# A change to a kernel

A Trainium2 kernel in raw Bass. Each change is traced through the code before it is run; then its result is given, and at the end why.

## The inputs

From the reference program:

~~~python
kernel_name = 'mk_flamingo_gated_d1_seqx_r4_1289a8'
~~~

The reference program's inputs, by name, type and shape:

~~~text
x: float32 [32, 128, 256]
ctx_1024: float32 [32, 128, 256]
g_xattn: float32 [1]
g_ffn: float32 [1]
L0_xattn_w: float32 [1, 1, 256]
L0_xattn_u: float32 [1, 1, 256]
L0_ffn_clip_x: float32 [1]
L0_ffn_clip_down: float32 [1]
L0_ffn_w_gate: float32 [704, 256]
L0_ffn_w_up: float32 [704, 256]
L0_ffn_w_down: float32 [256, 704]
~~~

## The kernel

This version passes the check below. Parts that the changes do not touch are left out, as marked.

~~~python
from contextlib import ExitStack
import concourse.bass as bass
from concourse import mybir
ALU = mybir.AluOpType
ACT = mybir.ActivationFunctionType
AX = mybir.AxisListType
F32 = mybir.dt.float32
BF16 = mybir.dt.bfloat16
I8 = mybir.dt.int8
I16 = mybir.dt.int16
P = 128
QMAX = 127.0
EPS = 1e-5
def wait(engine, semaphore, value):
    if isinstance(value, int) and value <= 0:
        return
    engine.wait_ge(semaphore, value)
def gated_rwkv_ffn(nc, x, ctx_kv, g_xattn, g_ffn, w, u, clip_x, clip_down, w_gate, w_up, w_down, out):
    SEQS, T, C = x.shape
    I = w_gate.shape[0]
    CH = C // P
    GS = 4
    GROUPS = SEQS // GS
    UNIT = GS * T
    GC = GS * C
    TOK = SEQS * T
    KI = I // P
    IR = I - KI * P
    KA = KI + 1
    BT = 1024
    BLOCKS = TOK // BT
    HB = KI * BT + BT // 2
    CK = 8
    CHUNKS = C // CK
    PAIRS = CHUNKS // 2
    CG = C // P
    LAGS = 2 * T - 1
    SLOTS = 6
    MADE = 10, 14, 18
    BATCHES = [0], [1], [2, 3], [4, 5], [6, 7]
    BY_POOL = 1, 1, 1, 2, 2, 2, 2, 2
    BANKS = 6
    HALF = CK * SEQS
    OWN_SEQS = 8
    assert T == P and IR == P // 2 and UNIT == 512 and CH == 2 and 2 * HALF == 512 and CG == 2
    with ExitStack() as stack:
        def sb(name, shape, dt=F32):
            return stack.enter_context(nc.sbuf_tensor(name, shape, dt))
        def sem(name):
            return stack.enter_context(nc.semaphore(name))
        x_all = sb("x_all", [P, SEQS * C])
        z_t = sb("z_t", [P, CH, TOK])
        xq = sb("xq", [P, 2, 2, CH, 512], BF16)
        wgT = sb("wgT", [P, CH, KA * P], BF16)
        wuT = sb("wuT", [P, CH, KA * P], BF16)
        wdT = sb("wdT", [P, KA + 1, C], BF16)
        w_scale = sb("w_scale", [P, 2, KA])
        ident = sb("ident", [P, P])
        ident_b = sb("ident_b", [P, P], BF16)
        ones = sb("ones", [P, P])
        flip = sb("flip", [P, P])
        small = sb("small", [P, 64])
        peaks = sb("peaks", [P, GROUPS])
        h_peaks = sb("h_peaks", [P, BLOCKS * KA])
        down_row = sb("down_row", [P, 2, C])
# ... lines 66 to 69 left out
        WC = KA * C
# ... lines 71 to 79 left out
        def loads_to(n):
            return len([i for i in range(n % SLOTS, n + 1, SLOTS) if i - GROUPS not in MADE])
        def lag_tile(j):
            return ring[(GROUPS + j) % SLOTS].rearrange("p (g t) -> p g t", t=T)
        z_all = hidden[:, 0:SEQS * C]
        z_flat = z_t[:, :, :].rearrange("p h n -> p (h n)")
# ... lines 86 to 102 left out
        def whole_x(b):
            return xq[:, b, :, :, :] if b < 2 else xq_late[b - 2]
        X_BY_POOL = [4, 5, 6, 7]
        def x_int(n):
            return whole_x(n // 2)[:, n % 2, :, :].bitcast(I16)
        def x_normed(n):
            return z_t[:, :, n * 512:(n + 1) * 512]
# ... lines 110 to 115 left out
        lag_dram = nc.dram_tensor("lag_w", [P, CG * LAGS], F32, kind="Internal")
        ps = stack.enter_context(nc.psum_tensor("ps", [P, 8, 512], F32))
        TURN = 6
        def z_bank(g):
            return (2, 6, 0)[g % 3]
        OUTS = BT // 256
        OUT = KI * 256
        CASTS = [(0, 0, 0, 2), (0, 0, 2, 4), (0, 0, 4, KI), (0, 0, KI, KA), (0, 1, 0, KI), (0, 2, 0, KI), (1, 0, KI, KA), (0, 3, 0, KI)] \
            + [c for b in range(1, BLOCKS) for c in ([(b, 0, KI, KA)] if b > 1 else []) + [(b, i, 0, KI) for i in range(OUTS)]]
        QUANTS = [(0, 0, 1, 4, KI), (0, 0, OUTS, KI, KA), (0, 1, 2, 0, KI), (0, 2, 3, 0, KI), (0, 3, 4, 0, KI),
                  (1, 0, 1, 0, KI), (1, 1, 2, 0, KI), (1, 2, 4, 0, KI)] \
            + [q for b in range(2, BLOCKS) for q in [(b, 0, OUTS, KI, KA), (b, 0, 2, 0, KI), (b, 2, 4, 0, KI)]]
        BY_DVE = [0, 1, CASTS.index((1, 0, KI, KA))]
        def kept(b, i, k, end):
            if k == KI:
                return hq[b % 2][:, OUTS * OUT:HB]
            return hq[b % 2][:, i * OUT + k * 256:i * OUT + end * 256]
        def inner(b, i, last, k, end):
            if k == KI:
                return hidden[:, b * HB + KI * BT:(b + 1) * HB]
            return hidden[:, b * HB:b * HB + KI * BT].rearrange("p (k n) -> p k n", n=BT)[:, k:end, i * 256:last * 256]
        def needed(n):
            return 1 + max(m for m, (b, i, k, _) in enumerate(CASTS) if b == n // OUTS and i == n % OUTS or b < n // OUTS
                           or b == n // OUTS and k == KI)
        EVEN = (KA + 1) // 2
        ODD = KA // 2
        SUMS = TOK // (2 * T)
        dve_sums = [15]
        pool_sums = [n for n in range(SUMS) if n not in dve_sums]
        def turned(g):
            return ps[:, 2 * (g % 3):2 * (g % 3) + 2, :].rearrange("p a n -> p (a n)")
        def group(tile, g):
            return tile[:, :, g * GS:(g + 1) * GS]
        names = ["g_x", "g_f", "clx", "cld", "tanh_x", "tanh_f", "sgx", "sgd", "s_x", "inv_x", "s_h", "inv_h",
                 "top", "out_scale"]
        S = {n: small[:, i:i + 1] for i, n in enumerate(names)}
# ... lines 152 to 172 left out
        s = {n: sem(n) for n in (
# ... lines 174 to 182 left out
            "hpeak_done", "h_top_done", "h_topT", "row_ps",
            "inv_done", "h_int", "h_int_own", "hq_done", "pad_set", "diag_done", "row_kept", "down_done", "ffn_done", "sum_done", "dve_sum_done", "out_done")}
        x_in = [sem(f"x_in{g}") for g in range(GROUPS)]
        ring_in = [sem(f"ring_in{i}") for i in range(SLOTS)]
        weights_in = s["gate_in"], s["up_in"], s["down_in"]
# ... lines 188 to 191 left out
        def seqs(tile, first, n):
            return tile[:, first * C:(first + n) * C].rearrange("p (b c) -> p b c", c=C)
        def half_bank(j, q):
            return ps[:, j % BANKS, :].rearrange("p (c q b) -> p q c b", q=2, b=SEQS)[:, q, :, :]
        @block.sync
        def _(sp):
            def load_values(name, src):
                sp.dma_start(S[name], src.rearrange("(a b) -> a b", a=1).broadcast_to([P, 1])) \
                    .then_inc(s[name + "_in"], 16)
            def load_ctx(g):
                if g >= SLOTS:
                    sp.wait_ge(s["ctx_back"], g - SLOTS + 1)
                sp.dma_start(ring[g % SLOTS].rearrange("p (b c) -> p b c", c=C),
                             ctx_v[:, g * GS:(g + 1) * GS, :]).then_inc(ring_in[g % SLOTS], 16)
            def load_x(g):
                sp.dma_start(seqs(x_all, g * GS, GS), x_v[:, g * GS:(g + 1) * GS, :]).then_inc(x_in[g], 16)
            def load_lags(j):
                before = GROUPS + j - SLOTS
                if before < GROUPS:
                    sp.wait_ge(s["ctx_back"], before + 1)
                else:
                    sp.wait_ge(s["ab_done"], before - GROUPS + 1)
                src = bass.AP(lag_dram, j * CK * LAGS, [[1, P], [LAGS, CK], [1, T]])
                sp.dma_start(lag_tile(j), src).then_inc(ring_in[(GROUPS + j) % SLOTS], 16)
            def load_weights(m):
                if m < 2:
# ... lines 218 to 266 left out
        def _(pool):
            nc.gpsimd.iota(lag_row[:, 0:T], [[-1, T]], base=T - 2, channel_multiplier=0,
                           allow_small_or_imprecise_dtypes=True).then_inc(s["lags_set"], 1)
            nc.gpsimd.iota(lag_row[:, T:LAGS], [[1, T - 1]], base=0, channel_multiplier=0,
                           allow_small_or_imprecise_dtypes=True).then_inc(s["lags_set"], 1)
            nc.gpsimd.memset(ones[:, :], 1.0).then_inc(s["ones_set"], 1)
            for i, value in enumerate((-0.5, EPS, -1.0)):
# ... lines 274 to 277 left out
            pool.wait_ge(s["ident_set"], 1)
            nc.gpsimd.tensor_copy(ident_b[:, :], ident[:, :]).then_inc(s["ident_set"], 1)
            pool.wait_ge(s["ident_set"], 2)
            nc.gpsimd.affine_select(out=flip[:, :], in_=ones[:, :], compare_op=ALU.is_equal, fill=0.0, base=1 - P,
                                    pattern=[[1, P]], channel_multiplier=1).then_inc(s["flip_set"], 1)
            def rstd1(g):
                pool.wait_ge(s["mv1_done"], g + 1)
                mean, var = mv1[:, g * GS:(g + 1) * GS, 0], mv1[:, g * GS:(g + 1) * GS, 1]
                nr, mr = nr1[:, g * GS:(g + 1) * GS], mr1[:, g * GS:(g + 1) * GS]
                nc.gpsimd.tensor_tensor(ve1[:, :], var, consts[:, 1, :], ALU.add).then_inc(s["ve1_done"], 1)
                pool.wait_ge(s["ve1_done"], g + 1)
                nc.gpsimd.tensor_tensor(rs1[:, :], ve1[:, :], consts[:, 0, :], ALU.pow).then_inc(s["rs1_done"], 1)
                pool.wait_ge(s["rs1_done"], g + 1)
                nc.gpsimd.tensor_tensor(nr, rs1[:, :], consts[:, 2, :], ALU.mult)
                nc.gpsimd.tensor_tensor(mr, rs1[:, :], mean, ALU.mult).then_inc(s["sc1_done"], 1)
# ... lines 293 to 306 left out
            def own_weights(i):
                j = MADE[i]
                pool.wait_ge(s["u_all_done"], 2)
                wait(pool, s["made"], 2 * i)
                for h in range(2):
                    first = j * CK + h * CK // 2
                    nc.gpsimd.tensor_tensor(own_parts[h].rearrange("p (g t) -> p g t", t=T),
                                            flip[:, :].rearrange("p (o t) -> p o t", o=1).broadcast_to([P, CK // 2, T]),
                                            u_all[:, first:first + CK // 2].rearrange("p (g o) -> p g o", o=1)
                                            .broadcast_to([P, CK // 2, T]), ALU.mult).then_inc(s["own_done"], 1)
            def add_own(i):
                for h in range(2):
                    pool.wait_ge(s["made_exp"], 2 * i + h + 1)
                    pool.wait_ge(s["own_done"], 2 * i + h + 1)
                    part = lag_tile(MADE[i])[:, h * CK // 2:(h + 1) * CK // 2, :]
                    nc.gpsimd.tensor_tensor(part, part, own_parts[h].rearrange("p (g t) -> p g t", t=T),
                                            ALU.add).then_inc(s["made"], 1)
            def residual(m):
                pool.wait_ge(s["mix_done"], 2 * m + 2)
                xs = x_all[:, :].rearrange("p (b c) -> p b c", c=C)[:, :, 2 * m * CK:2 * (m + 1) * CK]
                nc.gpsimd.tensor_tensor(xs, xs, mixed[:, m % 2, :, :].rearrange("p c b -> p b c"),
                                        ALU.add).then_inc(s["x1_done"], 1)
            def residual_half(j, first):
                pool.wait_ge(s["mix_done"], j + 1)
                xs = x_all[:, :].rearrange("p (b c) -> p b c", c=C)[:, first:SEQS, j * CK:(j + 1) * CK]
                part = mixed[:, j // 2 % 2, j % 2 * CK:(j % 2 + 1) * CK, first:SEQS]
                nc.gpsimd.tensor_tensor(xs, xs, part.rearrange("p c b -> p b c"), ALU.add).then_inc(s["x1_done"], 1)
            for g in range(GROUPS):
                rstd1(g)
            pool.wait_ge(s["sc1_done"], GROUPS)
            nc.gpsimd.memset(wdT[IR:P, KI, :], 0.0).then_inc(s["pad_set"], 1)
            pool.wait_ge(s["pad_set"], 1)
# ... lines 339 to 341 left out
            nc.gpsimd.iota(lag_abs, [[1, T]], base=1 - T, channel_multiplier=1,
                           allow_small_or_imprecise_dtypes=True).then_inc(s["lag_abs_set"], 1)
            pool.wait_ge(s["u_all_done"], 1)
            nc.gpsimd.tensor_scalar(u_all, u_all, -1.0, 1.0, ALU.add, ALU.mult).then_inc(s["u_all_done"], 1)
# ... lines 346 to 355 left out
            def normalise_last(g):
                pool.wait_ge(s["sc2_done"], g + 1)
                for n in range((g + 1) * GS - BY_POOL[g], (g + 1) * GS):
                    last = nc.gpsimd.tensor_scalar(z_all[:, n * C:(n + 1) * C], x_all[:, n * C:(n + 1) * C], rs2[:, n:n + 1],
                                                   mr2[:, n:n + 1], ALU.mult, ALU.add)
                last.then_inc(s["z_last"], 1)
# ... lines 362 to 369 left out
            def quantise_x(n):
                pool.wait_ge(s["x_int_own"], 3)
                pool.wait_ge(s["x_int_act"], 2)
                nc.gpsimd.tensor_scalar(x_int(n), x_normed(n), S["inv_x"], 1.0, ALU.mult, ALU.mult).then_inc(s["x_int_pool"], 1)
            def multiply(b, i):
                n, k = EVEN * b + i, 2 * i
                pool.wait_ge(s["silu_done"], KA * b + k + 3)
                pool.wait_ge(s["up_kept"], EVEN + n + 1)
                nc.gpsimd.tensor_tensor(hidden[:, b * HB + k * BT:b * HB + (k + 1) * BT], silu_even[n % 2],
                                        up_even[n % 2], ALU.mult).then_inc(s["h_even"], 1)
# ... lines 380 to 392 left out
        def _(act):
# ... lines 394 to 396 left out
            def lag_weights():
                act.wait_ge(s["lags_set"], 2)
                act.wait_ge(s["w_in"], 16)
                for i in range(CG):
                    nc.scalar.activation(lag_w[:, i, :], lag_row, ACT.Exp, scale=wu[:, i:i + 1]) \
                        .then_inc(s["lag_done"], 1)
                act.wait_ge(s["u_in"], 16)
                act.wait_ge(s["lag_done"], CG)
                nc.scalar.activation(lag_w[:, :, T - 1], wu[:, CG:2 * CG], ACT.Exp).then_inc(s["lag_done"], 1)
                act.wait_ge(s["lag_done"], CG + 1)
                act.dma_start(lag_dram[:, :], lag_w.rearrange("p i j -> p (i j)")).then_inc(s["lag_stored"], 16)
            def exp_k(g):
                act.wait_ge(s["ctx_back"], g + 1)
                nc.scalar.activation(group(ek, g), turned(g).rearrange("p (b c) -> p c b", c=C), ACT.Exp).then_inc(s["ek_done"], 1)
            def exp_z(g):
                act.wait_ge(s["sc1_done"], g + 1)
                xs = seqs(x_all[:, :], g * GS, GS)
                for i in range(GS):
                    n = g * GS + i
                    last = nc.scalar.activation(ez[:, n, :], xs[:, i, :], ACT.Exp,
                                                scale=nr1[:, n:n + 1], bias=mr1[:, n:n + 1])
                last.then_inc(s["ez_done"], 1)
            def reciprocal(m):
                act.wait_ge(s["den_done"], 2 * m + 2)
                wait(act, s["rden_done"], m)
                nc.scalar.activation(lnd, den[:, m % 2, :], ACT.Ln).then_inc(s["ln_done"], 1)
                act.wait_ge(s["ln_done"], m + 1)
                wait(act, s["mix_done"], 2 * m - 2)
                nc.scalar.activation(rden[:, m % 2, :], lnd, ACT.Exp, scale=-1.0).then_inc(s["rden_done"], 1)
            def reciprocal_half(j):
                m, i = j // 2, j % 2
                cols = slice(i * HALF, (i + 1) * HALF)
                act.wait_ge(s["den_done"], j + 1)
                act.wait_ge(s["rden_done"], m)
                nc.scalar.activation(lnd[:, cols], den[:, m % 2, cols], ACT.Ln).then_inc(s["ln_half"], 1)
                act.wait_ge(s["ln_half"], i + 1)
                act.wait_ge(s["mix_done"], 2 * m - 2)
                nc.scalar.activation(rden[:, m % 2, cols], lnd[:, cols], ACT.Exp, scale=-1.0).then_inc(s["rden_half"], 1)
            def normalise(g):
                act.wait_ge(s["sc2_done"], g + 1)
                xs = seqs(x_all[:, :], g * GS, GS)
                for i in range(GS - BY_POOL[g]):
                    n = g * GS + i
                    last = nc.scalar.activation(z_all[:, n * C:(n + 1) * C], xs[:, i, :], ACT.Identity,
                                                scale=rs2[:, n:n + 1], bias=mr2[:, n:n + 1])
                last.then_inc(s["z_done"], 1)
            def keep_z(g):
                act.wait_ge(s["zT"], g + 1)
                nc.scalar.activation(z_t[:, :, g * UNIT:(g + 1) * UNIT], ps[:, z_bank(g):z_bank(g) + 2, :],
                                     ACT.Copy).then_inc(s["z_kept"], 1)
            def quantise_weights(m):
                act.wait_ge(s["w_rec"], m + 1)
                cols, parts, inverse = (C, KA, w_inv[:, m, :]) if m < 2 else (KA * P, CH, down_inv)
                for i in range(parts):
                    last = nc.scalar.activation(w_int[:, i * cols:(i + 1) * cols], w_nat[m][:, i * cols:(i + 1) * cols],
                                                ACT.Copy, scale=inverse[:, i:i + 1])
                last.then_inc(s["w_quant"], 1)
            def cast_weights(m):
                act.wait_ge(s["w_quant"], m + 1)
                wait(act, s["w_turned"], m)
                nc.scalar.activation(w_intb[:, :], w_int[:, :], ACT.Copy).then_inc(s["w_cast"], 1)
            def keep_weights(m):
                act.wait_ge(s["w_turned"], m + 1)
                banks = ps[:, TURN:TURN + 2, 0:KA * P // 2].bitcast(BF16)
                if m < 2:
                    nc.scalar.activation((wgT, wuT)[m][:, :, :], banks, ACT.Copy).then_inc(s["w_stored"], 1)
                else:
                    banks = banks.rearrange("p h (k n) -> p h k n", n=P)
                    nc.scalar.activation(wdT[:, 0:KI, :].rearrange("p k (h n) -> p h k n", n=P), banks[:, :, 0:KI, :], ACT.Copy)
                    for h, rows in enumerate((slice(0, IR), slice(IR, P))):
                        last = nc.scalar.activation(wdT[rows, KI + h, :].rearrange("p (h n) -> p h n", n=P),
                                                    banks[rows, :, KI, :], ACT.Copy)
                    last.then_inc(s["w_stored"], 1)
            def exp_clips():
                act.wait_ge(s["clx_in"], 16)
                nc.scalar.activation(S["sgx"], S["clx"], ACT.Exp, scale=-1.0).then_inc(s["clips_done"], 1)
                act.wait_ge(s["cld_in"], 16)
                nc.scalar.activation(S["sgd"], S["cld"], ACT.Exp, scale=-1.0).then_inc(s["clips_done"], 1)
            def tanh_ffn():
                nc.scalar.preload_act_table(ACT.Silu)
                act.wait_ge(s["g_f_in"], 16)
                nc.scalar.activation(S["tanh_f"], S["g_f"], ACT.Tanh).then_inc(s["tanh_done"], 1)
# ... lines 479 to 483 left out
            exp_z(4)
            for g in range(5, GROUPS):
                exp_k(g)
            for g in range(5, GROUPS):
                exp_z(g)
            act.wait_ge(s["lag_abs_set"], 1)
# ... lines 490 to 494 left out
            def make_lags(i):
                j = MADE[i]
                act.wait_ge(s["lag_abs_done"], 1)
                act.wait_ge(s["ab_done"], j - SLOTS + 1)
                for c in range(CK):
                    n = j * CK + c
                    last = nc.scalar.activation(lag_tile(j)[:, c, :], lag_abs, ACT.Exp, scale=w_all[:, n:n + 1])
                    if c % (CK // 2) == CK // 2 - 1:
                        last.then_inc(s["made_exp"], 1)
# ... lines 504 to 519 left out
            for j in range(2):
                last = nc.scalar.activation(down_row[:, j, :], ps[:, 5, 0:C], ACT.Copy)
            last.then_inc(s["row_kept"], 1)
            normalise(0)
            normalise(1)
            tanh_ffn()
            for g in range(2, GROUPS):
                normalise(g)
                keep_z(g - 2)
            keep_z(GROUPS - 2)
            keep_z(GROUPS - 1)
            act.wait_ge(s["inv_x_done"], 1)
            for n in range(2):
# ... lines 533 to 535 left out
            for b in range(BLOCKS):
                for k in range(KA):
                    cols = BT if k < KI else BT // 2
                    banks = [ps[:, 4 * (k % 2) + 2 * m:4 * (k % 2) + 2 * m + 2, :].rearrange("p a n -> p (a n)")[:, 0:cols]
                             for m in range(2)]
                    act.wait_ge(s["gate_done"], KA * b + k + 1)
# ... lines 542 to 571 left out
        def _(dve):
            prep = [0]
            def link(ins):
                prep[0] += 1
                ins.then_inc(s["prep"], 1)
                dve.wait_ge(s["prep"], prep[0])
            def product(g):
                dve.wait_ge(s["ek_done"], g + 1)
                nc.vector.tensor_tensor(group(pk, g), group(ek, g), turned(g).rearrange("p (b c) -> p c b", c=C),
                                        ALU.mult).then_inc(s["pk_done"], 1)
            def weight_scales(m):
                dve.wait_ge(weights_in[m], 48 if m < 2 else 32)
                rows = w_nat[m].rearrange("p (k c) -> p k c", c=C if m < 2 else KA * P)
                scale, inverse = (w_scale[:, m, :], w_inv[:, m, :]) if m < 2 else (down_scale, down_inv)
                link(nc.vector.tensor_reduce(scale, rows, AX.X, ALU.max, apply_absolute_value=True))
                link(nc.vector.tensor_scalar(scale, scale, 1.0 / QMAX, None, ALU.mult))
                nc.vector.reciprocal(inverse, scale).then_inc(s["w_rec"], 1)
            def stats1(g):
                dve.wait_ge(x_in[g], 16)
                wait(dve, s["mv1_done"], g)
                xs = seqs(x_all[:, :], g * GS, GS)
                for i in range(GS):
                    last = nc.vector.bn_stats(bn1[:, i, :], xs[:, i, :])
                last.then_inc(s["bn1_done"], 1)
                dve.wait_ge(s["bn1_done"], g + 1)
                for i in range(GS):
                    last = nc.vector.bn_aggr(mv1[:, g * GS + i, :], bn1[:, i, :])
                last.then_inc(s["mv1_done"], 1)
            def stats2(n, h):
                return nc.vector.bn_stats(bn2[:, n, h, :], x_all[:, n * C + h * P:n * C + (h + 1) * P])
            def early_stats(first, n):
                dve.wait_ge(s["x1_done"], PAIRS // 2)
                for i in range(first, first + n):
                    stats2(i, 0)
# ... lines 606 to 618 left out
            def denominator(j):
                dve.wait_ge(s["ab_done"], j + 1)
                if j == 0:
                    dve.wait_ge(s["ez_done"], GROUPS)
                m, i = j // 2, j % 2
                if i == 0:
                    wait(dve, s["ln_done"], m - 1)
                nc.vector.scalar_tensor_tensor(den[:, m % 2, i * HALF:(i + 1) * HALF].rearrange("p (c b) -> p c b", b=SEQS),
                                               ez[:, :, j * CK:(j + 1) * CK].rearrange("p b c -> p c b"), 1.0, half_bank(j, 0),
                                               ALU.add, ALU.mult).then_inc(s["den_done"], 1)
            def mix(j):
                m, i = j // 2, j % 2
                if m < PAIRS - 1:
                    dve.wait_ge(s["rden_done"], m + 1)
                else:
                    dve.wait_ge(s["rden_half"], i + 1)
                if i == 0:
                    wait(dve, s["x1_done"], m - 1)
                nc.vector.scalar_tensor_tensor(mixed[:, m % 2, i * CK:(i + 1) * CK, :], half_bank(j, 1), S["tanh_x"],
                                               rden[:, m % 2, i * HALF:(i + 1) * HALF].rearrange("p (c b) -> p c b", b=SEQS),
                                               ALU.mult, ALU.mult).then_inc(s["mix_done"], 1)
            def residual_own():
                j = CHUNKS - 1
                dve.wait_ge(s["mix_done"], CHUNKS)
                xs = x_all[:, :].rearrange("p (b c) -> p b c", c=C)[:, 0:OWN_SEQS, j * CK:(j + 1) * CK]
                part = mixed[:, j // 2 % 2, j % 2 * CK:(j % 2 + 1) * CK, 0:OWN_SEQS]
                nc.vector.tensor_tensor(xs, xs, part.rearrange("p c b -> p b c"), ALU.add).then_inc(s["x1_own"], 1)
            def peak_z(g):
                dve.wait_ge(s["z_done"], g + 1)
                dve.wait_ge(s["z_last"], g + 1)
                nc.vector.tensor_reduce(peaks[:, g:g + 1], z_all[:, g * GC:(g + 1) * GC], AX.X, ALU.max,
                                        apply_absolute_value=True).then_inc(s["peak_done"], 1)
            def sigmoid_clips():
                dve.wait_ge(s["clips_done"], 2)
                for n in ("sgx", "sgd"):
                    link(nc.vector.tensor_scalar(S[n], S[n], 1.0, None, ALU.add))
                    link(nc.vector.reciprocal(S[n], S[n]))
            def down_diagonals():
                for h in range(CH):
                    link(nc.vector.tensor_scalar(down_diag[:, h, :], ident[:, :], down_scale[:, h:h + 1], None,
                                                 ALU.mult))
# ... lines 660 to 667 left out
            stats1(6)
            for g in range(5, GROUPS):
                product(g)
            stats1(7)
# ... lines 672 to 695 left out
            denominator(CHUNKS - 2)
            mix(CHUNKS - 4)
            mix(CHUNKS - 3)
            early_stats(done, 1)
            mix(CHUNKS - 2)
            denominator(CHUNKS - 1)
            early_stats(done + 1, 5)
            mix(CHUNKS - 1)
            residual_own()
            for g in range(GROUPS):
                if g == 4:
                    peak_z(0)
                if g >= 6:
                    peak_z(g - 5)
                late_stats(g)
                if g == 0:
                    early_stats(SEQS - 2, 2)
            for g in range(GROUPS - 5, GROUPS):
                peak_z(g)
            def global_peak(tile, prefix, quotient, scale, inverse):
                nc.vector.tensor_reduce(S["top"], tile, AX.X, ALU.max,
                                        apply_absolute_value=True).then_inc(s[prefix + "_done"], 1)
                dve.wait_ge(s[prefix + "T"], 1)
                link(nc.vector.tensor_reduce(top_all, ps[:, 4, 0:P], AX.X, ALU.max))
                link(nc.vector.tensor_scalar(scale, top_all, quotient, 1.0 / QMAX, ALU.mult, ALU.mult))
                link(nc.vector.reciprocal(inverse, scale))
            dve.wait_ge(s["peak_done"], GROUPS)
            global_peak(peaks[:, :], "top", S["sgx"], S["s_x"], S["inv_x"])
            nc.vector.sem_inc(s["h_odd"], ODD)
            nc.vector.sem_inc(s["inv_x_done"], 1)
            def quantise_x(n, h=None):
                dve.wait_ge(s["z_kept"], n + 1)
                halves = slice(0, CH) if h is None else slice(h, h + 1)
                nc.vector.tensor_scalar(x_int(n)[:, halves, :], x_normed(n)[:, halves, :], S["inv_x"], None, ALU.mult) \
                    .then_inc(s["x_int_own"], 1)
            def cast(dst):
                nc.vector.tensor_scalar(dst, dst.bitcast(I16), QMAX, -QMAX - 1.0, ALU.min, ALU.max).then_inc(s["xq_done"], 1)
            for n in range(2):
                quantise_x(n, 0)
                dve.wait_ge(s["x_int_own"], n + 1)
                cast(whole_x(0)[:, n, 0, :])
                dve.wait_ge(s["x_int_act"], n + 1)
                cast(whole_x(0)[:, n, 1, :])
            nc.vector.tensor_scalar(mix_scale[:, :, :], w_scale[:, :, :], S["s_x"], None, ALU.mult).then_inc(s["scale_x"], 1)
            quantise_x(3)
            dve.wait_ge(s["x_int_own"], 3)
            dve.wait_ge(s["x_int_act"], 3)
            cast(whole_x(1))
            def multiply(b, k):
                cols = BT if k < KI else BT // 2
                dve.wait_ge(s["silu_done"], KA * b + k + 3)
                dve.wait_ge(s["up_done"], KA * b + k + 1)
                nc.vector.scalar_tensor_tensor(
                    hidden[:, b * HB + k * BT:b * HB + k * BT + cols],
                    ps[:, 6:8, :].rearrange("p a n -> p (a n)")[:, 0:cols],
                    mix_scale[:, 1, k:k + 1], silu_out[:, 1, 0:cols], ALU.mult, ALU.mult).then_inc(s["h_odd"], 1)
            def peak(b, k):
                cols = BT if k < KI else BT // 2
                if k % 2:
                    dve.wait_ge(s["h_odd"], ODD * (b + 1) + k // 2 + 1)
                else:
                    dve.wait_ge(s["h_even"], EVEN * b + k // 2 + 1)
                nc.vector.tensor_reduce(h_peaks[:, KA * b + k:KA * b + k + 1], hidden[:, b * HB + k * BT:b * HB + k * BT + cols],
                                        AX.X, ALU.max, apply_absolute_value=True).then_inc(s["hpeak_done"], 1)
            for b in range(BLOCKS):
                if b > 0:
                    peak(b - 1, 4)
                else:
                    dve.wait_ge(s["scale_x"], 1)
                multiply(b, 1)
                peak(b, 1)
                if b == 0:
                    dve.wait_ge(s["x_int_pool"], 2)
                    cast(whole_x(2))
                else:
                    peak(b, 0)
                multiply(b, 3)
                if b == 0:
                    peak(b, 0)
                if b == 1:
                    dve.wait_ge(s["x_int_pool"], 4)
                    cast(whole_x(3))
                peak(b, 3)
                multiply(b, 5)
                peak(b, 2)
                peak(b, 5)
            peak(BLOCKS - 1, 4)
            dve.wait_ge(s["hpeak_done"], BLOCKS * KA)
            global_peak(h_peaks[:, :], "h_top", S["sgd"], S["s_h"], S["inv_h"])
            nc.vector.sem_inc(s["inv_done"], 1)
            def quantise_h(b, i, k, end):
                dst = kept(b, i, k, end).bitcast(I16)
                nc.vector.tensor_scalar(dst if k == KI else dst.rearrange("p (k n) -> p k n", n=256), inner(b, i, i + 1, k, end),
                                        S["inv_h"], None, ALU.mult).then_inc(s["h_int_own"], 1)
            def cast_h(n):
                b, i, k, end = CASTS[n]
                dst = kept(b, i, k, end)
                src = dst.bitcast(I16)
                if n in BY_DVE:
                    dve.wait_ge(s["h_int_own"], BY_DVE.index(n) + 1)
                else:
                    done = [m for m, (at_, first, last, k0, k1) in enumerate(QUANTS)
                            if at_ == b and (k0, k1) == (k, end) and first <= i < last]
                    dve.wait_ge(s["h_int"], done[0] + 1)
                if k < KI and b * OUTS + i >= 2:
                    src = pair_int[(b * OUTS + i) // 2 % 2][:, :, i % 2 * 256:(i % 2 + 1) * 256]
                nc.vector.tensor_scalar(dst, src, QMAX, -QMAX - 1.0, ALU.min, ALU.max).then_inc(s["hq_done"], 1)
            def evict(n):
                dve.wait_ge(s["down_done"], n + 1)
                wait(dve, s["sum_done"], len([i for i in pool_sums if i <= n - 8]))
                dst = ps[:, n % 8, :] if n in dve_sums else ffn[n // 4 % 2][:, n % 4, :]
                nc.vector.scalar_tensor_tensor(dst, ps[:, n % 8, :], S["out_scale"], flat_row, ALU.mult, ALU.mult) \
                    .then_inc(s["ffn_done"], 1)
            def add_rest(n):
                dve.wait_ge(s["ffn_done"], n + 1)
                xs = x_all[:, n * 2 * C:(n + 1) * 2 * C]
                nc.vector.tensor_tensor(xs, xs, ps[:, n % 8, :], ALU.add).then_inc(s["dve_sum_done"], 1)
            cast = 0
            for n in BY_DVE[0:2]:
                quantise_h(*CASTS[n])
                cast_h(n)
                cast += 1
            dve.wait_ge(s["tanh_done"], 2)
            link(nc.vector.tensor_tensor(S["out_scale"], S["s_h"], S["tanh_f"], ALU.mult))
            dve.wait_ge(s["row_kept"], 1)
            for n in range(SUMS):
                while cast < needed(min(n + (1 if n < 2 else 2), SUMS - 1)):
                    if cast == BY_DVE[2]:
                        quantise_h(*CASTS[cast])
                    cast_h(cast)
                    cast += 1
                evict(n)
                if n in dve_sums:
                    add_rest(n)
        @block.tensor
        def _(pe):
            def reverse(g):
                pe.wait_ge(ring_in[g % SLOTS], 16 * (g // SLOTS + 1))
                wait(pe, s["pk_done"], g - 2)
                for i in range(2):
                    half = slice(i * GC // 2, (i + 1) * GC // 2)
                    last = nc.tensor.matmul(turned(g)[:, half], flip[:, :], ring[g % SLOTS][:, half], start=True, stop=True)
                last.then_inc(s["ctx_back"], 1)
            def accumulate(j):
                n = GROUPS + j
                if j in MADE:
                    pe.wait_ge(s["made"], 2 * MADE.index(j) + 2)
                else:
                    pe.wait_ge(ring_in[n % SLOTS], 16 * loads_to(n))
                if j == 0:
                    pe.wait_ge(s["pk_done"], GROUPS)
                wait(pe, s["mix_done"], j - BANKS + 1)
                for c in range(CK):
                    end = min(c + 2, CK)
                    last = nc.tensor.matmul(ps[:, j % BANKS, c * 2 * SEQS:end * 2 * SEQS], lag_tile(j)[:, c, :],
                                            ekp[:, (j * CK + c) * 2 * SEQS:(j * CK + end) * 2 * SEQS], start=True, stop=True)
                last.then_inc(s["ab_done"], 1)
            def turn_weights(m):
                pe.wait_ge(s["w_cast"], m + 1)
                wait(pe, s["w_stored"], m)
                for h in range(CH):
                    bank = ps[:, TURN + h, 0:KA * P // 2].bitcast(BF16)
                    for k in range(KA):
                        at_ = k * C + h * P if m < 2 else (h * KA + k) * P
                        last = nc.tensor.transpose(bank[:, k * P:(k + 1) * P], w_intb[:, at_:at_ + P], ident_b[:, :])
                last.then_inc(s["w_turned"], 1)
            def turn_z(g):
                pe.wait_ge(s["z_done"], g + 1)
                pe.wait_ge(s["z_last"], g + 1)
                if g == 1:
                    pe.wait_ge(s["w_stored"], 3)
                wait(pe, s["z_kept"], g - 2)
                for h in range(CH):
                    for i in range(GS):
                        n = g * GS + i
                        last = nc.tensor.transpose(ps[:, z_bank(g) + h, i * T:(i + 1) * T],
                                                   z_all[:, n * C + h * P:n * C + (h + 1) * P], ident[:, :])
                last.then_inc(s["zT"], 1)
            def idle_products(n):
                for i in range(n):
                    nc.tensor.matmul(ps[:, TURN, 0:P], flip[:, :], ident[:, :], start=True, stop=True)
            pe.wait_ge(s["ident_set"], 1)
            pe.wait_ge(s["flip_set"], 1)
            idle_products(12)
            for g in range(GROUPS):
                reverse(g)
                if g < 4:
                    idle_products(5)
            for j in range(CHUNKS):
                accumulate(j)
                if j in (14, 23):
                    turn_weights((14, 23).index(j))
            turn_weights(2)
            def row_of_scales():
                pe.wait_ge(s["diag_done"], 1)
                pe.wait_ge(s["mix_done"], CHUNKS - 2)
                for h in range(CH):
                    last = nc.tensor.matmul(ps[:, 5, h * P:(h + 1) * P], ones[:, :], down_diag[:, h, :], start=True, stop=True)
                last.then_inc(s["row_ps"], 1)
            row_of_scales()
            def idle_wide(n):
                for i in range(n):
                    nc.tensor.matmul(ps[:, 5, :], ident_b[:, :], wgT[:, 0, 0:512], start=True, stop=True)
            for g in range(GROUPS):
                turn_z(g)
                if 3 <= g < GROUPS - 1:
                    pe.wait_ge(s["row_kept"], 1)
                    idle_wide(2)
            def every_partition(prefix):
                pe.wait_ge(s[prefix + "_done"], 1)
                nc.tensor.transpose(ps[:, 4, 0:P], S["top"].broadcast_to([P, P]),
                                    ident[:, :]).then_inc(s[prefix + "T"], 1)
            every_partition("top")
            idle_wide(8)
            pe.sem_inc(s["up_kept"], EVEN)
            pe.sem_inc(s["silu_done"], 2)
            pe.wait_ge(s["z_kept"], GROUPS - 1)
            def gate_up(b):
                for k in range(KA):
                    for m, wT in ((0, wgT), (1, wuT)):
                        if m == 0:
                            pe.wait_ge(s["silu_done"], KA * b + k + 1)
                        elif k % 2 == 0:
                            pe.wait_ge(s["up_kept"], EVEN * (b + 1) + k // 2)
                        else:
                            pe.wait_ge(s["h_odd"], ODD * (b + 1) + k // 2)
                        for j in range(2):
                            if k == 1 and m == 1 and j == 0:
                                pe.wait_ge(s["z_kept"], GROUPS)
                            if k == 0 and m == 0 and b > 0:
                                pe.wait_ge(s["xq_done"], b + 4)
                            for h in range(CH):
                                if k == 0 and m == 0 and b == 0:
                                    pe.wait_ge(s["xq_done"], 2 * j + h + 1)
                                dst = ps[:, 4 * (k % 2) + 2 * m + j, :] if k < KI else \
                                    ps[j * IR:(j + 1) * IR, 4 * (k % 2) + 2 * m, :]
                                rows_ = P if k < KI else IR
                                last = nc.tensor.matmul(dst, wT[:, h, k * P:k * P + rows_], whole_x(b)[:, j, h, :],
                                                        start=(h == 0), stop=(h == CH - 1))
                        last.then_inc(s[("gate_done", "up_done")[m]], 1)
            for b in range(BLOCKS):
                gate_up(b)
            def idle_last(n):
                for i in range(n):
                    nc.tensor.matmul(ps[:, 7, :], ident_b[:, :], wgT[:, 0, 0:512], start=True, stop=True)
            pe.wait_ge(s["h_odd"], ODD * (BLOCKS + 1) - 1)
            idle_last(14)
            pe.wait_ge(s["h_odd"], ODD * (BLOCKS + 1))
            every_partition("h_top")
            idle_last(6)
            def down(n):
                b, i = n // OUTS, n % OUTS
                if n == 0:
                    pe.wait_ge(s["pad_set"], 2)
                if n >= 8:
                    pe.wait_ge(s["ffn_done"], n - 7)
                for k in range(KA):
                    if n == 0 and k in (0, 2, 4, KI):
                        pe.wait_ge(s["hq_done"], (0, 2, 4, KI).index(k) + 1)
                    elif k == 0:
                        pe.wait_ge(s["hq_done"], needed(n))
                    for j in range(2):
                        tok = i * 256 + j * P
                        if k < KI:
                            at_, tile = i * OUT + k * 256 + j * P, k
                        else:
                            at_, tile = OUTS * OUT + tok % (BT // 2), KI + tok // (BT // 2)
                        last = nc.tensor.matmul(ps[:, n % 8, j * C:(j + 1) * C], hq[b % 2][:, at_:at_ + P], wdT[:, tile, :],
                                                start=(k == 0 and j == 0), stop=(k == KA - 1), skip_group_check=True)
                last.then_inc(s["down_done"], 1)
            for n in range(SUMS):
                down(n)
_INS = ['x', 'ctx_1024', 'g_xattn', 'g_ffn', 'L0_xattn_w', 'L0_xattn_u', 'L0_ffn_clip_x', 'L0_ffn_clip_down',
        'L0_ffn_w_gate', 'L0_ffn_w_up', 'L0_ffn_w_down']
def kernel(**inputs):
    import numpy as _np
    import concourse.bacc as _bacc
    from concourse import mybir as _mybir
    from concourse.bass_utils import run_bass_kernel_spmd as _run
    nc = _bacc.Bacc("TRN2", target_bir_lowering=False, num_devices=1)
    arrays, args = {}, []
    for name in _INS:
        a = _np.ascontiguousarray(inputs[name])
        arrays[f"in_{name}"] = a
        args.append(nc.dram_tensor(f"in_{name}", a.shape, _mybir.dt.from_np(a.dtype), kind="ExternalInput").ap())
    out = nc.dram_tensor("out_0", arrays["in_x"].shape, _mybir.dt.float32, kind="ExternalOutput").ap()
    gated_rwkv_ffn(nc, *args, out)
    r = _run(nc, [arrays], core_ids=[0])
    return r.results[0]["out_0"]
~~~

## The check

Each version is built for the chip and then run in the instruction-level simulator with its race detector on. The run must end, and the outputs must be finite and agree with the reference within bounds. A version can fail by a data race, a semaphore race, a deadlock, NaN or inf, wrong values, a read of memory that it has not written, or a refusal by the build. The simulator fills memory that was never written with NaN and refuses most reads of bytes that still belong to an earlier tile. The race detector takes semaphore waits and drains, with what follows from them, as order. Queue order serves between TensorE's matmuls and transposes, except in the row-tile case below; on another engine it does not order a compute instruction's write after an earlier compute instruction's read, whatever the distance. It also counts as data races, when nothing orders them, two engines on one PSUM bank and 32-partition quadrant, reads included; two matmuls from different row tiles of one tiling mode into one bank and quadrant; and two Pool instructions in which different Q7 cores both read or both write the same 16 partitions, the cores being counted from each operand's start partition. A wait on an engine's compute instruction covers its earlier compute instructions. Most reads of SBUF or PSUM bytes last written under another tensor's name are refused, padding included.

## Change 1, to the kernel above

~~~diff
--- before.py
+++ after.py
@@ -893,20 +893,20 @@
                     last = nc.tensor.matmul(ps[:, 5, h * P:(h + 1) * P], ones[:, :], down_diag[:, h, :], start=True, stop=True)
                 last.then_inc(s["row_ps"], 1)
             row_of_scales()
-            def idle_wide(n):
+            def idle_wide(n, bank=4):
                 for i in range(n):
-                    nc.tensor.matmul(ps[:, 5, :], ident_b[:, :], wgT[:, 0, 0:512], start=True, stop=True)
+                    nc.tensor.matmul(ps[:, bank, :], ident_b[:, :], wgT[:, 0, 0:512], start=True, stop=True)
+            idle_wide(24)
             for g in range(GROUPS):
                 turn_z(g)
-                if 3 <= g < GROUPS - 1:
-                    pe.wait_ge(s["row_kept"], 1)
-                    idle_wide(2)
+                if g < GROUPS - 1:
+                    idle_wide(4)
             def every_partition(prefix):
                 pe.wait_ge(s[prefix + "_done"], 1)
                 nc.tensor.transpose(ps[:, 4, 0:P], S["top"].broadcast_to([P, P]),
                                     ident[:, :]).then_inc(s[prefix + "T"], 1)
             every_partition("top")
-            idle_wide(8)
+            idle_wide(8, 5)
             pe.sem_inc(s["up_kept"], EVEN)
             pe.sem_inc(s["silu_done"], 2)
             pe.wait_ge(s["z_kept"], GROUPS - 1)
~~~

### Trace

1. Hunk by hunk.
 - `idle_wide(n, bank=4)`: gains a bank argument. It writes `ps[:, bank, :]` and reads `ident_b` and `wgT[:, 0, 0:512]`.
 - `idle_wide(24)`: new, between `row_of_scales()` and `turn_z(0)`, into bank 4.
 - In the `turn_z` loop: `pe.wait_ge(s["row_kept"], 1)` goes. `idle_wide(2)` into bank 5 for g 3..6 becomes `idle_wide(4)` into bank 4 for g 0..6.
 - `idle_wide(8)` becomes `idle_wide(8, 5)`: still bank 5.

2. Sizes and operand legality. Both operands are BF16 in SBUF, 128 partitions. The output is 512 fp32 columns, exactly one 2 KiB bank, which is the Trainium skill's PSUM limit for one matmul. With 64 rows left over and KA*P columns, `wgT` is the same slice as before. Each call has `start=True, stop=True`, so no group stays open. The form is unchanged; only position and bank differ.

3. Is `wgT` written before the 24 new matmuls? Formerly the first read came after `turn_z(1)`, which waits `w_stored` 3. Now it precedes `turn_z(0)`. `turn_weights(2)` stands earlier on the PE queue and runs `wait(pe, s["w_stored"], m)` with m = 2. `keep_weights(0)` writes all of `wgT[:, :, :]` and gives `w_stored` 1; `keep_weights(1)` writes `wuT` and gives 2. So PE has passed a value of 2 that includes the `wgT` store. `keep_weights(2)` may still be running, but it writes `wdT` only.

4. `ident_b` comes from Pool with `ident_set` 2. Pool waits for 2 before it makes `flip`, and PE waits `flip_set` 1 at its start, so the identity is complete; `turn_weights` has read it too.

5. Is bank 4 still being read by DVE when the 24 matmuls begin? `accumulate(j)` writes bank j % 6: bank 4 holds j = 4, 10, 16, 22, 28. The last readers are `denominator(28)` and `mix(28)`. `row_of_scales` waits `mix_done` >= CHUNKS - 2 = 30. Each `mix` adds 1, so 30 means mixes 0..29 are complete, `mix(28)` (value 29) among them. `denominator(28)` feeds `rden`, which `mix(28)` waits on. The remaining `mix(30)` and `mix(31)` read banks 0 and 1. Bank 4 is free.

6. Other users of bank 4 in this stretch. The tensor block is printed whole. `turned(5)` used banks 4 and 5, but `accumulate(0)` waits `pk_done` 8 and long precedes this. `z_bank` gives 2, 6, 0, so `turn_z` and `keep_z` touch 2,3, 6,7 and 0,1. `turn_weights` uses 6 and 7. The ACT row copy reads bank 5 while the idle matmuls now fill bank 4: different banks, hence no collision.

7. Does the transpose of `every_partition("top")` clash with idle writes in bank 4? It is a later PE write, and PE writes land in issue order by the Trainium skill's PSUM page. It overwrites columns 0:128, all that DVE reads in `ps[:, 4, 0:P]`. The last idle products in bank 4 follow `turn_z(6)`, before it. After the transpose the eight go to bank 5, so DVE's `top_all` read in bank 4 has no PE neighbour.

8. The removed wait: it guarded ACT's `down_row` copies, which read `ps[:, 5, 0:C]`. The first write of bank 5 after it is now `idle_wide(8, 5)`. What orders that? On ACT the copies with `row_kept` precede `normalise(0)`, whose last activation increments `z_done`. `turn_z(0)` on PE waits `z_done` >= 1, and a wait on an ACT instruction covers its earlier ones. That closes before `turn_z(0)` itself, well before bank 5 is written. DVE keeps its own `row_kept` wait.

9. `gate_up` k = 1, m = 0 writes banks 4 and 5. It must follow DVE's `top_all` read of bank 4. Its earlier matmuls wait `xq_done`, raised by DVE after `inv_x` was linked; this is untouched.

10. Deadlock: no wait is added, one is dropped, no increment changes. PE gets 24 extra matmuls before `turn_z(0)`; nothing earlier waits on them. `row_ps` is incremented before them.

11. Partly unseen code (`late_stats`, `rstd2`) cannot add a PE write to bank 4, because the PE block is complete. Weighing up: the riskiest access is `idle_wide(24)` in bank 4, closed by `pe.wait_ge(s["mix_done"], CHUNKS - 2)`, with `wgT` closed by `w_stored` 2 and bank 5 by `z_done`. The forecast is that the check will pass.

Verdict before the run: it passes the check (chance of passing: 93 in 100).

### Result

The version passed the check. It also gave the right result on a Trainium2 chip.

## Why change 1 passed

A near version failed with a data race:

~~~text
PsumBankConflict: PSUM bank conflict (core 0): DVE READ(ps) and the earlier PE WRITE(ps) both use PSUM bank 4, partitions 0-31, and nothing orders them: the earlier instruction is PE instruction #467 and engine DVE is only synchronized with PE instructions through #459.
Prior Instruction I-2110 :  PE Matmult out=[dt.float32@ps_set+2048:[[4096, 128], [1, 512]]] in=[dt.bfloat16@wgT_set:[[1536, 128], [1, 512]], dt.bfloat16@ident_b_set:[[128, 128], [1, 128]]] start_tensor_calc=True stop_tensor_calc=True tile_size=(128, 128) tile_position=(0, 0) 
[cut]
~~~

From that version to this one:

~~~diff
--- before.py
+++ after.py
@@ -894,7 +894,7 @@
                 last.then_inc(s["row_ps"], 1)
             row_of_scales()
-            def idle_wide(n):
+            def idle_wide(n, bank=4):
                 for i in range(n):
-                    nc.tensor.matmul(ps[:, 4, :], ident_b[:, :], wgT[:, 0, 0:512], start=True, stop=True)
+                    nc.tensor.matmul(ps[:, bank, :], ident_b[:, :], wgT[:, 0, 0:512], start=True, stop=True)
             idle_wide(24)
             for g in range(GROUPS):
@@ -907,5 +907,5 @@
                                     ident[:, :]).then_inc(s[prefix + "T"], 1)
             every_partition("top")
-            idle_wide(8)
+            idle_wide(8, 5)
             pe.sem_inc(s["up_kept"], EVEN)
             pe.sem_inc(s["silu_done"], 2)
~~~

The place most likely to break is bank 4 around the peak transpose. `every_partition("top")` transposes into `ps[:, 4, 0:P]`, and DVE reads that region in `link(nc.vector.tensor_reduce(top_all, ps[:, 4, 0:P], AX.X, ALU.max))` after waiting only on `topT`. PE matmuls issued after that transpose are not covered by the wait. `idle_wide(8, 5)` puts those eight in bank 5, so PE leaves bank 4 alone while DVE reads.

In the near version the helper wrote bank 4 always and the call was `idle_wide(8)`. Its message names a DVE read and PE matmult #467 in bank 4, with DVE synchronized only through #459: eight instructions past the synchronized point, which fits the eight matmuls after the transpose. The deciding rule, that two engines on one bank and quadrant need an order, is on the PSUM skill page and in the message.

Before the transpose, bank 4 is free because `row_of_scales` waits `mix_done` at CHUNKS - 2, past `mix(28)`. Bank 5 is safe without the removed `row_kept` wait: ACT's `down_row` copies precede `normalise(0)`, whose `z_done` `turn_z(0)` awaits.

The trace in hindsight. The forecast was right. Step 7 decided it: the last eight matmuls go to bank 5, so DVE's read of bank 4 has no PE neighbour. Steps 5 and 8 close two other real risks, the early use of bank 4 and the dropped `row_kept` wait. Recounted: bank 4 takes j = 4, 10, 16, 22, 28; `mix(28)` brings `mix_done` to 29, below the awaited 30; mixes 30 and 31 use banks 0 and 1. Step 11 touches the left-out `late_stats` and `rstd2` but rests on the tensor block, which is printed whole. The pass settles the doubt over bank 5 for the simulator, and the chip run gave the right result too.

To carry over. When filler matmuls are moved between PSUM banks, check for each call which engine may still read that bank, and whether its wait covers PE instructions issued after the signalling one. When a wait is dropped, find the wait on the same engine's queue, ahead of the access it guarded, that already implies it.
